# A change to a kernel

A Trainium2 kernel in Tile for eight cores. Each change is traced through the code before it is run; then its result is given, and at the end why.

## The inputs

From the reference program:

~~~python
kernel_name = 'mk_sandwich_d1_jaxref_r4_f5bb2b'
~~~

The reference program's inputs, by name, type and shape, before any split over the cores:

~~~text
L0_attn_x: bfloat16 [8, 512, 256]
L0_attn_Wqk_t: bfloat16 [256, 256]
L0_attn_Wv_t: bfloat16 [256, 256]
L0_attn_Wo_t: bfloat16 [256, 256]
L0_attn_tau_t: bfloat16 [16, 1, 1]
L0_attn_Wqk_c: bfloat16 [256, 256]
L0_attn_Wv_c: bfloat16 [256, 256]
L0_attn_Wo_c: bfloat16 [256, 256]
L0_attn_tau_c: bfloat16 [8, 1, 1]
L0_attn_ln1_w: bfloat16 [256]
L0_attn_ln1_b: bfloat16 [256]
L0_attn_ln2_w: bfloat16 [256]
L0_attn_ln2_b: bfloat16 [256]
L0_attn_gamma1: bfloat16 [256]
L0_attn_gamma2: bfloat16 [256]
L0_ffn_w_router: bfloat16 [256, 8]
L0_ffn_w1: bfloat16 [8, 256, 1024]
L0_ffn_b1: bfloat16 [8, 1024]
L0_ffn_w2: bfloat16 [8, 1024, 256]
L0_ffn_b2: bfloat16 [8, 256]
~~~

## The kernel

This version passes the check below. Parts that the changes do not touch are left out, as marked.

~~~python
import concourse.bass as bass
from concourse import mybir
from concourse.libnrt import TRN2_NUM_CORES_PER_NODE as NODE
from concourse.libnrt import PhysicalAddress, get_dma_mask_from_physical, logical_to_physical_core_id
BF = mybir.dt.bfloat16
F = mybir.dt.float32
U32 = mybir.dt.uint32
I16 = mybir.dt.int16
I32 = mybir.dt.int32
ET = mybir.EngineType
A = mybir.AluOpType
AF = mybir.ActivationFunctionType
X = mybir.AxisListType.X
EPS = 1e-5
RSQRT = AF.Abs_reciprocal_sqrt
T_RSQRT, T_EXP, T_GELU = "abs_reciprocal_sqrt_and_small", "exp_and_others", "gelu_apprx_tanh_and_others"
NSB = 8
WHY = "counts of this core's 512 tokens, bounded by construction"
def phys(logical, node):
    return logical_to_physical_core_id(logical, node, trn_type="TRN2")
def mask(src, dst, node):
    return get_dma_mask_from_physical(phys(src, node), phys(dst, node))
def input_shard_spec():
    return {"L0_attn_x": (("core_a", "core_b", "hbm"), None, None)}
def kernel(tc, ins, outs):
    nc = tc.nc
    def behind(inst, prev):
        tc.add_manual_dep(inst.ins, prev.ins.name, mybir.DependencyInfo(mybir.DependencyClass.NoSync, mybir.DependencyReason.DATA))
    with tc.tile_pool(name="cp", bufs=1) as cp, tc.tile_pool(name="sp", bufs=2) as sp:
        ap_cm = tc.tile_pool(name="ap", bufs=2)
        wp = ap_cm.__enter__()
        pp_cm = tc.tile_pool(name="pp", bufs=1, space=bass.MemoryType.PSUM)
        pp = pp_cm.__enter__()
        n_ps = [0]
        def big(dt=F):
            n_ps[0] += 1
            return pp.tile([128, 1024 if dt == F else 2048], dt, name=f"big{n_ps[0]}", tag="big", bufs=2)
        def one(tag, dt=F):
            n_ps[0] += 1
            return pp.tile([128, 512 if dt == F else 1024], dt, name=f"{tag}{n_ps[0]}", tag=tag, bufs=3 if tag == "sb" else 1)
        def mt(tag, dt=F):
            n_ps[0] += 1
            return mp.tile([128, 512 if dt == F else 1024], dt, name=f"m{tag}{n_ps[0]}", tag=tag, bufs=4)
        def sm(dt=F):
            return mt("s", dt)
        x = cp.tile([128, 4, 256], BF, name="x")
        xv = ins["L0_attn_x"][0].rearrange("(p t) d -> p t d", t=4)
        nc.sync.dma_start(out=x[:, 0:2, :], in_=xv[:, 0:2, :])
        nc.scalar.dma_start(out=x[:, 2:4, :], in_=xv[:, 2:4, :])
        rows1 = cp.tile([4, 128], BF, name="rows1")
        rows = cp.tile([84, 128], BF, name="rows")
        tau_b = cp.tile([128, 16], BF, name="tau_b")
        def loadw(name, dst):
            nc.sync.dma_start(out=dst, in_=ins[name].rearrange("(k p) e -> p k e", p=128))
        def loadrow(dst, name):
            nc.sync.dma_start(out=dst, in_=ins[name].rearrange("(k p) -> k p", p=128))
        wt = wp.tile([128, 2, 512], BF, name="wt", bufs=1)
# ... lines 58 to 62 left out
        wr = cp.tile([128, 2, 9], BF, name="wr")
        loadw("L0_ffn_w_router", wr[:, :, 0:8])
        gam = wp.tile([128, 2, 256], BF, name="gam", bufs=1)
        nc.sync.dma_start(out=gam[:, 0, :], in_=ins["L0_attn_gamma1"][:].partition_broadcast(128))
        wo_t = wp.tile([128, 2, 264], BF, name="wo_t", bufs=1)
        loadw("L0_attn_Wo_t", wo_t[:, :, 0:256])
        nc.sync.dma_start(out=gam[:, 1, :], in_=ins["L0_attn_gamma2"][:].partition_broadcast(128))
        wo_c = wp.tile([128, 2, 264], BF, name="wo_c", bufs=1)
        loadw("L0_attn_Wo_c", wo_c[:, :, 0:256])
        tauc_b = cp.tile([128, 8], BF, name="tauc_b")
# ... lines 73 to 77 left out
        wqk_c = wp.tile([128, 2, 256], BF, name="wqk_c", bufs=1)
        loadw("L0_attn_Wqk_c", wqk_c[:])
        wv_c = wp.tile([128, 2, 256], BF, name="wv_c", bufs=1)
        loadw("L0_attn_Wv_c", wv_c[:])
        w1 = cp.tile([128, 8, 2, 1024], BF, name="w1")
        w2 = cp.tile([128, 8, 8, 256], BF, name="w2")
# ... lines 84 to 86 left out
        ident = cp.tile([128, 128], BF, name="ident")
        epst = cp.tile([128, 1], F, name="epst")
        eps2 = cp.tile([128, 1], F, name="eps2")
        wrm = wp.tile([128, 512], BF, name="wrm", bufs=1)
        qA = wp.tile([128, 4, 16, 32], BF, name="qA", bufs=1)
        qB = wp.tile([128, 4, 16, 32], BF, name="qB", bufs=1)
        V = wp.tile([128, 4, 16, 17], BF, name="V", bufs=1)
        onesF = wp.tile([128, 128], F, name="onesF", bufs=1)
        cmask = wp.tile([128, 128], F, name="cmask", bufs=1)
        iota8 = cp.tile([128, 4, 8], F, name="iota8")
        utri = cp.tile([128, 128], BF, name="utri")
        onesB = cp.tile([128, 128], BF, name="onesB")
        iota1 = cp.tile([128, 512], I16, name="iota1")
        every = cp.tile([128, 8, 4, 256], BF, name="every")
        xg = cp.tile([128, 2, 2, 1024], BF, name="xg")
        yeb = [cp.tile([128, 2, 1024], BF, name=f"ye{i}") for i in range(2)]
        mv0 = cp.tile([128, 4, 2], F, name="mv0")
        r0 = cp.tile([128, 4, 1], F, name="r0")
        r1 = cp.tile([128, 4, 1], F, name="r1")
        nm1 = cp.tile([128, 4, 1], F, name="nm1")
        st16 = cp.tile([128, 16], F, name="st16")
        st16r = cp.tile([128, 16], F, name="st16r")
        vec1 = cp.tile([128, 4], F, name="vec1")
        vec = cp.tile([128, 84], F, name="vec")
        xh = wp.tile([128, 4, 256], BF, name="xh", bufs=1)
        xT = wp.tile([128, 2, 512], BF, name="xT", bufs=1)
        lnT = wp.tile([128, 2, 512], BF, name="lnT", bufs=1)
        sq_ = wp.tile([128, 4, 16, 16], F, name="sq_", bufs=1)
        q2 = cp.tile([128, 4, 16], F, name="q2")
        rem = cp.tile([128, 4, 16], F, name="rem")
        aT, bT = {}, {}
        bm = [wp.tile([128, 4, 512], BF, name=f"bm{i}", bufs=1) for i in range(2)]
        Xc = cp.tile([128, 4, 8], F, name="Xc")
        XR = cp.tile([128, 4, 8], F, name="XR")
        csb = cp.tile([128, 8], F, name="csb")
        tauc = cp.tile([128, 2], F, name="tauc")
        att = wp.tile([128, 4, 256], BF, name="att", bufs=1)
        wT = wp.tile([128, 2, 2, 256], BF, name="wT", bufs=1)
        nm0 = cp.tile([128, 4, 1], F, name="nm0")
        attT = wp.tile([128, 2, 512], BF, name="attT", bufs=1)
        Y = []
        def Yv(t, n=256):
            return Y[t][:, 0:n]
        def tsl(t):
            return slice(t * 128, t * 128 + 128)
        with tc.manual_schedule(engines={ET.PE, ET.DVE, ET.Activation, ET.Pool}):
            nc.scalar.preload_act_table_set(T_RSQRT)
            nc.vector.memset(wrm[:], 0.0)
            nc.gpsimd.memset(ident[:], 1.0)
            nc.gpsimd.affine_select(out=ident[:], in_=ident[:], compare_op=A.is_equal, fill=0.0, base=0,
                                    pattern=[[-1, 128]], channel_multiplier=1)
            nc.gpsimd.memset(epst[:], EPS)
# ... lines 139 to 147 left out
            def warm0(n, cols=512):
                for _ in range(n):
                    nc.tensor.matmul(scr[:, 0:cols], lhsT=wrm[:, 0:128], rhs=wrm[:, 0:cols], start=True, stop=True)
            def xTt(t):
                for k in range(2):
                    nc.tensor.transpose(xps[:, k * 512 + t * 128 : k * 512 + t * 128 + 128], x[:, t, k * 128 : k * 128 + 128], ident[:])
            warm0(5)
            sts = [sp.tile([128, 6], F, name="st", tag="st", bufs=4) for _ in range(4)]
# ... lines 156 to 172 left out
            nc.vector.scalar_tensor_tensor(out=nm1[:], in0=mv0[:, :, 0:1], scalar=-1.0, in1=r1[:], op0=A.mult, op1=A.mult)
            nc.tensor.transpose(vps[:, 0:4], rows1[:], ident[0:4, 0:4])
            warm0(2)
            for k in range(2):
                wv_ = wt[:, k, 0:256].rearrange("p (h d) -> p h d", d=16)
                nc.gpsimd.tensor_tensor(out=wv_, in0=wv_, in1=st16[:].unsqueeze(2).to_broadcast([128, 16, 16]), op=A.mult)
            for i, w in enumerate((wo_t, wo_c)):
                for k in range(2):
# ... lines 181 to 185 left out
            nc.vector.tensor_copy(out=vec1[:], in_=vps[:, 0:4])
            lq = [one("sb", BF), one("sb", BF), one("sb", BF), one("sa", BF)]
            lps = [[lq[0][:, 0:256], lq[1][:, 0:256]], [lq[2][:, 0:256], lq[3][:, 0:256]]]
            for h in range(2):
                for t in (2 * h, 2 * h + 1):
                    for k in range(2):
                        o = t % 2 * 128
                        nc.tensor.transpose(lps[h][k][:, o : o + 128], xh[:, t, k * 128 : k * 128 + 128], ident[:])
                hs = slice(256 * h, 256 * h + 256)
                nc.vector.tensor_scalar(out=lnT[:, 0, hs], in0=lps[h][0], scalar1=vec1[:, 0:1], scalar2=vec1[:, 2:3],
                                        op0=A.mult, op1=A.add)
                nc.scalar.activation(lnT[:, 1, hs], lps[h][1], AF.Identity, scale=vec1[:, 1:2], bias=vec1[:, 3:4])
                warm0(1)
            nc.scalar.preload_act_table_set(T_EXP)
            for k in range(2):
                nc.vector.tensor_copy(out=xT[:, k, :], in_=xps[:, k * 512 : k * 512 + 512])
            def proj(ps, w, n):
                for t in range(4):
                    for k in range(2):
                        nc.tensor.matmul(ps[:, t * n : t * n + n], lhsT=lnT[:, k, t * 128 : t * 128 + 128], rhs=w[:, k, :],
                                         start=k == 0, stop=k == 1)
            pjt = {}
            def pq(g):
                return pjt[g].rearrange("p (t h d) -> p t h d", t=4, d=16)
            def projq(g):
                proj(pjt[g], wt[:, :, 64 * g : 64 * g + 64], 64)
            def hsl(g):
                return slice(4 * g, 4 * g + 4)
            def qsum(g):
                nc.vector.reduce_sum(out=q2[:, :, hsl(g)], in_=sq_[:, :, hsl(g), :], axis=X)
            def qsplit(g, n=1):
                hs = slice(4 * g, 4 * g + 4 * n)
                def col(q, i):
                    return q[:, :, hs, i : i + 1].rearrange("p t h o -> p t (h o)")
                nc.vector.tensor_copy(out=col(qA, 16), in_=q2[:, :, hs])
                nc.vector.tensor_copy(out=col(qB, 19), in_=q2[:, :, hs])
                nc.vector.tensor_tensor(out=rem[:, :, hs], in0=q2[:, :, hs], in1=col(qA, 16), op=A.subtract)
                nc.vector.tensor_tensor(out=col(qA, 17), in0=q2[:, :, hs], in1=col(qA, 16), op=A.subtract)
                nc.vector.tensor_tensor(out=col(qB, 20), in0=q2[:, :, hs], in1=col(qA, 16), op=A.subtract)
                nc.vector.tensor_tensor(out=col(qA, 18), in0=rem[:, :, hs], in1=col(qA, 17), op=A.subtract)
                nc.vector.tensor_tensor(out=col(qB, 21), in0=rem[:, :, hs], in1=col(qA, 17), op=A.subtract)
            def abT(g, act):
                ps = [one("sb", BF), one("sb", BF)]
                for j, src in enumerate((qA, qB)):
                    for t in range(4):
                        nc.tensor.transpose(ps[j][:, t * 128 : t * 128 + 128],
                                            src[:, t, 4 * g : 4 * g + 4, :].rearrange("p h d -> p (h d)"), ident[:])
                aT[g] = wp.tile([128, 512], BF, name="aT", tag="aT")
                bT[g] = wp.tile([128, 512], BF, name="bT", tag="bT")
# ... lines 235 to 270 left out
            def sqp(g):
                nc.gpsimd.tensor_tensor(out=sq_[:, :, hsl(g), :], in0=qA[:, :, hsl(g), 0:16], in1=qA[:, :, hsl(g), 0:16], op=A.mult)
            sqp(1)
            nc.gpsimd.memset(bm[1][:], 0.0)
            NU = 24
            PS, E = {}, {}
# ... lines 277 to 292 left out
            def ex(u):
                w = 512 if u % 3 else 256
                ps = PS[u][:].rearrange("p (i n) -> p i n", i=2)
                E[u] = wp.tile([128, 2, w], BF, name="E", tag=f"E{w}", bufs=6 if u % 3 else 3)
                nc.scalar.activation(E[u][:], ps[:, :, 0:w], AF.Exp, scale=2.0)
            def up(pr_, i, jb, ib):
                n, o = ((1, 128 * ib), (2, 128 * ib - 128), (0, 128 * ib - 256), (2, 384))[jb]
                return E[3 * pr_ + n][:, i, o : o + 128]
            lowb = {}
            def T(u):
                pr_, n = divmod(u, 3)
                blocks = [(i, a, b) for i in range(2) for a, b in (((2, 3),), ((0, 1), (0, 2), (0, 3)), ((1, 2), (1, 3)))[n]]
                ps = one("sb", BF) if u < NU - 1 else sm(BF)
                w = len(blocks) * 128
                Lt = wp.tile([128, w], BF, name="Lt", tag=f"L{w}", bufs=3)
                for q, (i, a, b) in enumerate(blocks):
                    nc.tensor.transpose(ps[:, q * 128 : q * 128 + 128], up(pr_, i, a, b), ident[:])
                    lowb[pr_, i, b, a] = Lt[:, q * 128 : q * 128 + 128]
                nc.vector.tensor_copy(out=Lt[:], in_=ps[:, 0:w])
            avt = {}
            def AV(pr_, half):
# ... lines 314 to 328 left out
                rc = wp.tile([128, 4, 2, 1], F, name="rc", tag="rc")
# ... lines 330 to 333 left out
            def attT_(k):
                ps = sm(BF) if k else one("sb", BF)
                for t in range(4):
                    nc.tensor.transpose(ps[:, tsl(t)], att[:, t, k * 128 : k * 128 + 128], ident[:])
                nc.vector.tensor_copy(out=attT[:, k, :], in_=ps[:, 0:512])
            def yinit(t):
                Y.append(mt("Y"))
                nc.scalar.activation(Yv(t), x[:, t, :], AF.Identity, scale=r0[:, t, :], bias=nm0[:, t, :])
            def yacc(k, last=False):
                for t in range(4):
                    nc.tensor.matmul(Yv(t, 264), lhsT=attT[:, k, tsl(t)], rhs=wo_t[:, k, :], start=False, stop=last, skip_group_check=True)
            def chain(g):
                nc.vector.tensor_copy(out=qB[:, :, hsl(g), 0:16], in_=qA[:, :, hsl(g), 0:16])
                qsum(g)
                qsplit(g)
            def qnat(g):
                nc.vector.tensor_copy(out=qA[:, :, hsl(g), 0:16], in_=pq(g))
                sqp(g)
                nc.gpsimd.tensor_copy(out=qB[:, :, hsl(g), 0:16], in_=qA[:, :, hsl(g), 0:16])
# ... lines 353 to 398 left out
            def vecs():
                ps = one("sb", BF)
                nc.tensor.transpose(ps[:, 0:84], rows[:], ident[0:84, 0:84])
                nc.vector.tensor_copy(out=vec[:], in_=ps[:, 0:84])
# ... lines 403 to 421 left out
            for u in range(NU):
# ... lines 423 to 426 left out
                if u == NU - 1:
                    pp_cm.__exit__(None, None, None)
                    mp_cm = tc.tile_pool(name="mp", bufs=1, space=bass.MemoryType.PSUM, reuse_waits="tile")
# ... lines 430 to 445 left out
            gbw = sm()
            def warm(n, cols=512):
                for _ in range(n):
                    nc.tensor.matmul(gbw[:, 0:cols], lhsT=ident[:], rhs=wt[:, 0, 0:cols], start=True, stop=True, skip_group_check=True)
# ... lines 450 to 452 left out
        def lntiles(name):
            return (cp.tile([128, 4, 2], F, name="mv" + name), cp.tile([128, 4, 1], F, name="r" + name),
                    cp.tile([128, 4, 1], F, name="nm" + name))
        def bn(src, mv, t):
            st = sp.tile([128, 6], F, name="st", tag="st", bufs=4)
            nc.vector.bn_stats(out=st[:], in_=src)
            nc.vector.bn_aggr(out=mv[:, t, :], in_=st[:])
        def rs(h, r, var):
            hs = slice(2 * h, 2 * h + 2)
            nc.scalar.activation(r[:, hs, :], var[:, hs, :], RSQRT, bias=epst[:])
        def neg(h, nmr, mean, r):
            hs = slice(2 * h, 2 * h + 2)
            nc.vector.scalar_tensor_tensor(out=nmr[:, hs, :], in0=mean[:, hs, :], scalar=-1.0, in1=r[:, hs, :], op0=A.mult, op1=A.mult)
        lcT = wp.tile([128, 2, 512], BF, name="lcT", bufs=1)
        qc = wp.tile([128, 4, 256], BF, name="qc", bufs=1)
        GI = wp.tile([128, 2, 128], F, name="GI", bufs=1)
        vT = wp.tile([128, 2, 512], BF, name="vT", bufs=1)
        L = wp.tile([128, 2, 128], F, name="L", bufs=1)
        nmx = cp.tile([128, 2], F, name="nmx")
        Pc = wp.tile([128, 2, 128], BF, name="Pc", bufs=1)
        den = cp.tile([128, 2], F, name="den")
        PW = wp.tile([128, 2, 264], BF, name="PW", bufs=1)
        mv2, r2, nm2 = lntiles("2")
        mv3, r3, nm3 = lntiles("3")
        _, r4, nm4 = lntiles("4")
        lgs = wp.tile([128, 4, 8], F, name="lgs", bufs=1)
        mc = wp.tile([128, 4, 8], F, name="mc", bufs=1)
        mx = cp.tile([128, 4, 8], F, name="mx")
        mi = cp.tile([128, 4, 8], U32, name="mi")
        x1 = cp.tile([128, 4, 256], F, name="x1")
        zh = cp.tile([128, 4, 256], BF, name="zh")
        ss = cp.tile([128, 4, 2, 2, 8], BF, name="ss")
        sf = cp.tile([128, 4, 2, 8], F, name="sf")
        mif = cp.tile([128, 4, 2], F, name="mif")
        nmc = cp.tile([128, 4, 1], F, name="nmc")
        v4 = cp.tile([128, 4, 1], F, name="v4")
        pr = cp.tile([128, 4, 8], F, name="pr")
        ps_ = cp.tile([128, 4, 1], F, name="ps_")
        gw = cp.tile([128, 4, 2], F, name="gw")
        cnti = cp.tile([1, 32], I32, name="cnti")
        cntf = cp.tile([1, 32], F, name="cntf")
        gg = cp.tile([128, 4, 2], F, name="gg")
        sq = ss[:].rearrange("p t a j e -> p t a (j e)")
        def regs(lo, engines, mn, mx_):
            return nc.values_load_multi_w_load_instructions(cnti[0:1, lo : lo + 8], engines=engines, min_val=mn, max_val=mx_,
                                                            skip_runtime_bounds_check_because=WHY)[1]
        shp = {}
        def shapes(key, eng, et):
            vals = regs(8, [et], 1, 512)
            shp[key] = [eng.shape_register(e) for e in range(8)]
            for e0 in range(0, 8, 4):
                eng.move_shape(shp[key][e0 : e0 + 4], [[(1, vals[e])] for e in range(e0, e0 + 4)])
        ALL = {ET.PE, ET.DVE, ET.Activation}
        with tc.manual_schedule(engines=ALL):
            yacc(1, True)
            warm(5)
            def stats(mv):
                sts = [sp.tile([128, 6], F, name="st", tag="st", bufs=4) for _ in range(4)]
                for t, ag in ((0, ()), (1, (0, 1)), (2, ()), (3, ())):
                    nc.vector.bn_stats(out=sts[t][:], in_=Yv(t))
                    for a in ag:
                        nc.vector.bn_aggr(out=mv[:, a, :], in_=sts[a][:])
                return lambda: [nc.vector.bn_aggr(out=mv[:, a, :], in_=sts[a][:]) for a in (2, 3)]
            aggr23 = stats(mv2)
            rs(0, r2, mv2[:, :, 1:2])
            neg(0, nm2, mv2[:, :, 0:1], r2)
            aggr23()
            tpp = [sm(BF), sm(BF)]
            def norm2(t):
                if t % 2 == 0:
                    nc.vector.tensor_scalar(out=xh[:, t, :], in0=Yv(t), scalar1=mv2[:, t, 0:1], scalar2=r2[:, t, :],
                                            op0=A.subtract, op1=A.mult)
                else:
                    nc.scalar.activation(xh[:, t, :], Yv(t), AF.Identity, scale=r2[:, t, :], bias=nm2[:, t, :])
                for k in range(2):
                    nc.tensor.transpose(tpp[k][:, tsl(t)], xh[:, t, k * 128 : k * 128 + 128], ident[:])
            def evac2(h):
                nc.vector.tensor_scalar(out=lcT[:, 0, h * 256 : h * 256 + 256], in0=tpp[0][:, h * 256 : h * 256 + 256], scalar1=vec[:, 64:65],
                                        scalar2=vec[:, 66:67], op0=A.mult, op1=A.add)
                nc.scalar.activation(lcT[:, 1, h * 256 : h * 256 + 256], tpp[1][:, h * 256 : h * 256 + 256], AF.Identity, scale=vec[:, 65:66],
                                     bias=vec[:, 67:68])
            def qk2(h):
                qps = sm()
                for i in range(2):
                    for k in range(2):
                        nc.tensor.matmul(qps[:, i * 256 : i * 256 + 256], lhsT=lcT[:, k, tsl(2 * h + i)], rhs=wqk_c[:, k, :],
                                         start=k == 0, stop=k == 1)
                nc.vector.tensor_copy(out=qc[:, 2 * h : 2 * h + 2, :].rearrange("p t d -> p (t d)"), in_=qps[:])
            norm2(0)
            norm2(1)
            warm(1)
            rs(1, r2, mv2[:, :, 1:2])
            neg(1, nm2, mv2[:, :, 0:1], r2)
# ... lines 546 to 548 left out
            evac2(1)
            nc.scalar.preload_act_table_set(T_EXP)
            qk2(0)
            warm(1)
            qk2(1)
            gps = sm()[:, 0:256]
            for t in range(4):
                for m in range(2):
                    nc.tensor.matmul(gps[:, tsl(m)], lhsT=qc[:, t, tsl(m)], rhs=qc[:, t, tsl(m)], start=t == 0 and m == 0, stop=t == 3,
                                     skip_group_check=True)
            nc.vector.scalar_tensor_tensor(out=GI[:], in0=gps.rearrange("p (m c) -> p m c", m=2), scalar=-0.5,
                                           in1=ident[:].unsqueeze(1).to_broadcast([128, 2, 128]), op0=A.mult, op1=A.mult)
            vps = [sm(), sm()]
            for m in range(2):
                for k in range(2):
                    nc.tensor.matmul(vps[m][:], lhsT=wv_c[:, k, tsl(m)], rhs=lcT[:, k, :], start=k == 0, stop=k == 1)
                if m == 0:
                    nc.scalar.copy(out=vT[:, m, :], in_=vps[m][:])
                    nc.tensor.matmul(gps, lhsT=onesF[:], rhs=GI[:].rearrange("p m c -> p (m c)"), start=False, stop=True,
                                     skip_group_check=True)
            warm(6)
            for m in range(2):
                nc.vector.scalar_tensor_tensor(out=L[:, m, :], in0=gps[:, tsl(m)], scalar=tauc[:, m : m + 1], in1=cmask[:],
                                               op0=A.mult, op1=A.add)
            for m in range(2):
                nc.vector.tensor_reduce(out=nmx[:, m : m + 1], in_=L[:, m, :], axis=X, op=A.max, negate=True)
                nc.scalar.activation(Pc[:, m, :], L[:, m, :], AF.Exp, bias=nmx[:, m : m + 1], accum_out=den[:, m : m + 1])
            nc.scalar.copy(out=vT[:, 1, :], in_=vps[1][:])
            for m in range(2):
                nc.vector.reciprocal(out=den[:, m : m + 1], in_=den[:, m : m + 1])
                nc.vector.tensor_scalar(out=Pc[:, m, :], in0=Pc[:, m, :], scalar1=den[:, m : m + 1], scalar2=None, op0=A.mult)
                ps = sm()
                nc.tensor.matmul(ps[:, 0:264], lhsT=Pc[:, m, :], rhs=wo_c[:, m, :], start=True, stop=True)
                if m == 0:
                    nc.scalar.copy(out=PW[:, m, :], in_=ps[:, 0:264])
                else:
                    nc.vector.tensor_copy(out=PW[:, m, :], in_=ps[:, 0:264])
            nc.scalar.preload_act_table_set(T_RSQRT)
            warm(1)
            for m in range(2):
                for t in range(4):
                    nc.tensor.matmul(Yv(t, 264), lhsT=vT[:, m, tsl(t)], rhs=PW[:, m, :], start=False, stop=m == 1, skip_group_check=True)
            warm(13)
            sqd = wp.tile([128, 256], F, name="sqd", bufs=1)
            def x1u(t):
                nc.vector.scalar_tensor_tensor(out=x1[:, t, :], in0=Yv(t), scalar=r3[:, t, :], in1=x[:, t, :], op0=A.mult, op1=A.add)
            def sq4(t):
                nc.scalar.activation(sqd[:], x1[:, t, :], AF.Square, bias=nmc[:, t, :], accum_out=v4[:, t, :])
            def zh_(t):
                nc.scalar.activation(zh[:, t, :], x1[:, t, :], AF.Identity, scale=r4[:, t, :], bias=nm4[:, t, :])
            yr = sq_[:].rearrange("p t h d -> p t (h d)")
            def x1v(t):
                nc.scalar.activation(yr[:, t, :], Yv(t), AF.Identity, scale=r3[:, t, :])
                nc.gpsimd.tensor_tensor(out=x1[:, t, :], in0=yr[:, t, :], in1=x[:, t, :], op=A.add)
            def lg(t):
                nc.vector.scalar_tensor_tensor(out=lgs[:, t, :], in0=mc[:, t, :], scalar=r3[:, t, :], in1=Xc[:, t, :], op0=A.mult, op1=A.add)
# ... lines 605 to 616 left out
            neg(1, nm3, mv3[:, :, 0:1], r3)
            nc.vector.tensor_tensor(out=nmc[:], in0=nm3[:], in1=mv0[:, :, 0:1], op=A.subtract)
            x1v(2)
            x1v(3)
# ... lines 621 to 627 left out
            nc.vector.tensor_copy(out=mif[:], in_=mi[:, :, 0:2])
            ib = mif[:].unsqueeze(3).to_broadcast([128, 4, 2, 8])
            iota8b = iota8[:].unsqueeze(2).to_broadcast([128, 4, 2, 8])
            nc.vector.tensor_tensor(out=ss[:, :, 0, :, :], in0=iota8b, in1=ib, op=A.is_equal)
            nc.vector.tensor_tensor(out=ss[:, :, 1, :, :], in0=iota8b, in1=ib, op=A.is_gt)
            x1u(1)
            sq4(1)
            nc.scalar.activation(r4[:], v4[:], RSQRT, bias=epst[:], scale=1.0 / 256)
            pos = sm()
            pv = pos[:, 0:64].rearrange("p (t a) -> p t a", t=4)
            nc.tensor.matmul(pv, lhsT=utri[:], rhs=sq[:, :, 0, :], start=True, stop=False, skip_group_check=True)
            for i in range(1, 4):
                nc.tensor.matmul(pv[:, i:4, :], lhsT=onesB[:], rhs=sq[:, 0 : 4 - i, 0, :], start=False, stop=False, skip_group_check=True)
            for i in range(4):
                nc.tensor.matmul(pv, lhsT=onesB[:], rhs=sq[:, i, 1, :].unsqueeze(1).to_broadcast([128, 4, 16]), start=False, stop=i == 3,
                                 skip_group_check=True)
            pos2 = sm()
            for i in range(4):
                nc.tensor.matmul(pos2[:, 0:32], lhsT=onesB[:], rhs=ss[:, i].rearrange("p a j e -> p (a j e)"), start=i == 0, stop=i == 3)
            warm(6)
            nc.vector.tensor_tensor(out=sf[:].rearrange("p t j e -> p t (j e)"), in0=pv, in1=sq[:, :, 0, :], op=A.mult)
            nc.vector.reduce_sum(out=gg[:], in_=sf[:], axis=X)
            P = cp.tile([128, 2, 4, 512], BF, name="P", bufs=1)
            def P_(j, t):
                nc.vector.tensor_scalar(out=P[:, j, t, :], in0=iota1[:], scalar1=gg[:, t, j : j + 1], scalar2=None, op0=A.is_equal)
            P_(0, 0)
            nc.vector.tensor_tensor(out=pr[:], in0=mx[:], in1=mx[:, :, 0:1].to_broadcast([128, 4, 8]), op=A.subtract)
            P_(0, 1)
            nc.vector.tensor_tensor(out=nm4[:], in0=nmc[:], in1=r4[:], op=A.mult)
            nc.vector.tensor_tensor(out=pr[:], in0=pr[:], in1=r4[:].to_broadcast([128, 4, 8]), op=A.mult)
            P_(0, 2)
            P_(0, 3)
            zh_(0)
            zh_(1)
            for t in (2, 3):
                nc.vector.tensor_scalar(out=zh[:, t, :], in0=x1[:, t, :], scalar1=r4[:, t, :], scalar2=nm4[:, t, :], op0=A.mult, op1=A.add)
            nc.scalar.preload_act_table_set(T_EXP)
            nc.scalar.activation(pr[:], pr[:], AF.Exp)
            nc.vector.tensor_copy(out=cntf[:], in_=pos2[0:1, 0:32])
            nc.vector.tensor_tensor(out=cnti[:, 8:16], in0=cntf[:, 0:8], in1=cntf[:, 8:16], op=A.add)
            nc.vector.tensor_scalar(out=cnti[:, 8:16], in0=cnti[:, 8:16], scalar1=1.0, scalar2=None, op0=A.max)
            nc.vector.tensor_copy(out=cnti[:, 0:8], in_=cntf[:, 0:8])
            nc.vector.tensor_copy(out=cnti[:, 16:32], in_=cntf[:, 16:32])
            P_(1, 0)
            cA = regs(0, [ET.DVE], 0, 512)
            P_(1, 1)
            sA = regs(16, [ET.DVE], 0, 512)
            P_(1, 2)
            sB = regs(24, [ET.DVE], 0, 512)
            P_(1, 3)
            shapes("dve", nc.vector, ET.DVE)
            gh = cp.tile([128, 4, 2, 2], BF, name="gh")
            shapes("act", nc.scalar, ET.Activation)
        mp_cm.__exit__(None, None, None)
        ap_cm.__exit__(None, None, None)
        ap_cm = tc.tile_pool(name="fw", bufs=2, reuse_waits="tile")
        wp = ap_cm.__enter__()
        pp_cm = tc.tile_pool(name="fp", bufs=1, space=bass.MemoryType.PSUM, reuse_waits="tile")
        fp = pp_cm.__enter__()
        def ft(tag, bufs, dt=F):
            n_ps[0] += 1
            return fp.tile([128, 512 if dt == F else 1024], dt, name=f"f{n_ps[0]}", tag=tag, bufs=bufs)
        with tc.manual_schedule(engines=ALL):
            xes = {}
            def takeA(e):
                xes[e] = wp.tile([128, 2, 1024], BF, name="xe", tag="xe", bufs=3)
                nc.vector.tensor_copy(out=xes[e][:, :, 0:512], in_=xg[:, :, 0, bass.ds(sA[e], 512)])
            def takeB(e):
                nc.vector.tensor_copy(out=xes[e][:, :, bass.ds(cA[e], 512)], in_=xg[:, :, 1, bass.ds(sB[e], 512)])
            def take(e):
                takeA(e)
                takeB(e)
            gx = [ft("h", 4) for _ in range(4)]
            for j in range(2):
                for t in range(4):
                    for k in range(2):
                        nc.tensor.matmul(gx[2 * j + k][:], lhsT=zh[:, t, k * 128 : k * 128 + 128], rhs=P[:, j, t, :], start=t == 0, stop=t == 3)
                if j == 0:
                    nc.scalar.copy(out=xg[:, 1, 0, 0:512], in_=gx[1][:])
                    nc.scalar.preload_act_table_set(T_GELU)
                    nc.vector.tensor_copy(out=xg[:, 0, 0, 0:512], in_=gx[0][:])
                    takeA(0)
                else:
                    nc.scalar.copy(out=xg[:, 1, 1, 0:512], in_=gx[3][:])
                    nc.vector.tensor_copy(out=xg[:, 0, 1, 0:512], in_=gx[2][:])
            ptp = [ft("y", 2, BF), ft("y", 2, BF), ft("t", 2, BF), ft("t", 2, BF)]
            def ptt(q, b):
                for i in range(4):
                    sb = 2 * q + b
                    nc.tensor.transpose(ptp[q][:, b * 512 + i * 128 : b * 512 + i * 128 + 128],
                                        P[:, sb // 4, i, sb % 4 * 128 : sb % 4 * 128 + 128], ident[:])
            for q in range(2):
                ptt(q, 0)
                ptt(q, 1)
                if q == 1:
                    shapes("pe", nc.tensor, ET.PE)
        PT = wp.tile([128, NSB, 512], BF, name="PTs", bufs=1)
        yS = wp.tile([128, 2, 2, 1024], BF, name="yS", bufs=1)
        hTs, ypss = {}, {}
        def ffn1(e, m):
            if m == 0:
                hTs[e] = wp.tile([128, 8, 512], BF, name="hT", tag="hT", bufs=2)
            pe, ac = shp["pe"][e], shp["act"][e]
            ps = ft("h", 4)
            for k in range(2):
                nc.tensor.matmul(ps[:].shape_from_register(pe), lhsT=w1[:, e, k, m * 128 : m * 128 + 128],
                                 rhs=xes[e][:, k, 0:512].shape_from_register(pe), start=k == 0, stop=k == 1)
            return nc.scalar.activation(hTs[e][:, m, :].shape_from_register(ac), ps[:].shape_from_register(ac), AF.Gelu_apprx_tanh,
                                        bias=vec[:, e * 8 + m : e * 8 + m + 1])
        def ffn2(e, k, ms):
            if 0 in ms:
                ypss[e, k] = ft("y", 2)
            yps, pe, dv = ypss[e, k], shp["pe"][e], shp["dve"][e]
            for m in ms:
                nc.tensor.matmul(yps[:].shape_from_register(pe), lhsT=w2[:, e, m, k * 128 : k * 128 + 128],
                                 rhs=hTs[e][:, m, :].shape_from_register(pe), start=m == 0, stop=m == 7)
            if 7 in ms:
                nc.vector.tensor_scalar(out=yeb[e % 2][:, k, 0:512].shape_from_register(dv), in0=yps[:].shape_from_register(dv),
                                        scalar1=vec[:, 68 + e * 2 + k : 69 + e * 2 + k], scalar2=None, op0=A.add)
        def give(e, k0, k1):
            nc.vector.tensor_copy(out=yS[:, k0:k1, 0, bass.ds(sA[e], 512)], in_=yeb[e % 2][:, k0:k1, 0:512])
            nc.vector.tensor_copy(out=yS[:, k0:k1, 1, bass.ds(sB[e], 512)], in_=yeb[e % 2][:, k0:k1, bass.ds(cA[e], 512)])
        def pt(q):
            nc.vector.tensor_copy(out=PT[:, 2 * q : 2 * q + 2, :].rearrange("p s n -> p (s n)"), in_=ptp[q][:])
        wsl = wp.tile([128, NSB], F, name="wsl", bufs=1)
        ysb = wp.tile([128, NSB, 256], BF, name="ysb", bufs=1)
        mv5, r5, nm5 = lntiles("5")
        mine = wp.tile([128, 4, 256], BF, name="mine", bufs=1)
        f5 = wp.tile([128, 4, 256], F, name="f5", bufs=1)
        with tc.manual_schedule(engines=ALL):
            takeB(0)
            pt(0)
            pt(1)
            for m in range(8):
                ffn1(0, m)
                if m in (1, 3, 5, 6):
                    ptt(2 + m // 4, (m // 2 % 2) if m < 6 else 1)
            take(1)
            pt(2)
            pt(3)
            nc.vector.reduce_sum(out=ps_[:], in_=pr[:], axis=X)
            nc.vector.reciprocal(out=ps_[:], in_=ps_[:])
            nc.vector.tensor_tensor(out=gw[:], in0=pr[:, :, 0:2], in1=ps_[:].to_broadcast([128, 4, 2]), op=A.mult)
            nc.vector.tensor_copy(out=gh[:, :, :, 0], in_=gw[:])
            nc.vector.tensor_tensor(out=gh[:, :, :, 1], in0=gw[:], in1=gh[:, :, :, 0], op=A.subtract)
            for t in range(4):
                nc.gpsimd.tensor_scalar(out=x1[:, t, :], in0=x1[:, t, :], scalar1=nm3[:, t, :], scalar2=None, op0=A.add)
            for e in range(8):
                for s in range(8):
                    if e < 7:
                        last_gelu = ffn1(e + 1, s)
                    ffn2(e, s // 4, range(s % 4 * 2, s % 4 * 2 + 2))
                    if e == 7 and s == 3:
                        give(7, 0, 1)
                    if s == 0 and e < 6:
                        take(e + 2)
                if e == 1:
                    wps = ft("t", 2)
                    for sb in range(NSB):
                        for i in range(4):
                            nc.tensor.matmul(wps[:, sb * 2 : sb * 2 + 2], lhsT=P[:, sb // 4, i, sb % 4 * 128 : sb % 4 * 128 + 128],
                                             rhs=gh[:, i, sb // 4, :], start=i == 0, stop=i == 3)
                    nc.vector.reduce_sum(out=wsl[:], in_=wps[:, 0 : 2 * NSB].rearrange("p (s a) -> p s a", a=2), axis=X)
                give(e, 0 if e < 7 else 1, 2)
            rsq = nc.scalar.preload_act_table_set(T_RSQRT)
            behind(rsq, last_gelu)
            tps = [ft("h", 4, BF) for _ in range(4)] + [ft("t", 2, BF)]
            at = {sb: (tps[sb // 2], sb % 2 * 256) for sb in range(NSB - 1)}
            at[NSB - 1] = (tps[4], 0)
            for k in range(2):
                for sb in range(NSB):
                    o = at[sb][1] + k * 128
                    nc.tensor.transpose(at[sb][0][:, o : o + 128], yS[:, k, sb // 4, sb % 4 * 128 : sb % 4 * 128 + 128], ident[:])
            for sb in range(NSB):
                src, w_ = at[sb][0][:, at[sb][1] : at[sb][1] + 256], wsl[:, sb : sb + 1]
                if sb not in (2, 3, 6):
                    nc.vector.tensor_scalar(out=ysb[:, sb, :], in0=src, scalar1=w_, scalar2=None, op0=A.mult)
                else:
                    nc.scalar.activation(ysb[:, sb, :], src, AF.Copy, scale=w_)
            opss = []
            for t in range(4):
                ops = ft("y" if t < 2 else "t", 2)
                opss.append(ops)
                for sb in (0, 2, 1, 4, 3, 5, 6, 7):
                    nc.tensor.matmul(ops[:, 0:256], lhsT=PT[:, sb, t * 128 : t * 128 + 128], rhs=ysb[:, sb, :],
                                     start=sb == 0, stop=sb == NSB - 1)
            sts = {}
            def bn5(t):
                sts[t] = sp.tile([128, 6], F, name="st", tag="st", bufs=4)
                nc.vector.bn_stats(out=sts[t][:], in_=opss[t][:, 0:256])
            def ag5(t):
                nc.vector.bn_aggr(out=mv5[:, t, :], in_=sts[t][:])
                behind(nc.scalar.activation(r5[:, t, :], mv5[:, t, 1:2], RSQRT, bias=epst[:]), rsq)
            def sub5(t):
                nc.vector.tensor_scalar(out=f5[:, t, :], in0=opss[t][:, 0:256], scalar1=mv5[:, t, 0:1], scalar2=None, op0=A.subtract)
            def out5(t):
                nc.vector.scalar_tensor_tensor(out=mine[:, t, :], in0=f5[:, t, :], scalar=r5[:, t, :], in1=x1[:, t, :], op0=A.mult, op1=A.add)
            bn5(0)
            for t in range(4):
# ... lines 827 to 830 left out
                out5(t)
        with tc.collective(replica_groups=[list(range(8))], shared_outs=[every[:]], sems=4) as cc:
            cc.wait_entry_barrier(synchronizes=[every[:]])
            for arm in tc.SwitchCoreId([ET.Pool, ET.SP], n=2 * NODE):
                core, node = arm.logical % 8, arm.node_id_4
                base = arm.logical - core
# ... lines 837 to 843 left out
                    nc.sync.dma_start(out=o[:, 0, :], in_=mine[:, t, :])
                    cc.wait_inc(cc.sems[t], sum(mask(base + c, base, node).bit_count() for c in range(1, 8)), acquire=[every[:, 1:8, t]])
                    nc.sync.dma_start(out=o[:, 1:8, :], in_=every[:, 1:8, t, :])
        pp_cm.__exit__(None, None, None)
        ap_cm.__exit__(None, None, None)
~~~

## The check

Each version is built for the chip and then run in the instruction-level simulator with its race detector on. The run must end, and the outputs must be finite and agree with the reference within bounds. A version can fail by a data race, a semaphore race, a deadlock, NaN or inf, wrong values, a read of memory that it has not written, or a refusal by the build. The simulator fills memory that was never written with NaN and refuses most reads of bytes that still belong to an earlier tile. Tile gives a tile its slot at its first write; tiles of one tag take their slots in the order in which the code first writes them, while other ready work may be reordered; a deadlock over slots is found when the kernel is built.

## Change 1, to the kernel above

~~~diff
--- before.py
+++ after.py
@@ -97,6 +97,7 @@
         utri = cp.tile([128, 128], BF, name="utri")
         onesB = cp.tile([128, 128], BF, name="onesB")
         iota1 = cp.tile([128, 512], I16, name="iota1")
+        PT = cp.tile([128, NSB, 512], BF, name="PTs")
         every = cp.tile([128, 8, 4, 256], BF, name="every")
         xg = cp.tile([128, 2, 2, 1024], BF, name="xg")
         yeb = [cp.tile([128, 2, 1024], BF, name=f"ye{i}") for i in range(2)]
@@ -644,12 +645,16 @@
             pos2 = sm()
             for i in range(4):
                 nc.tensor.matmul(pos2[:, 0:32], lhsT=onesB[:], rhs=ss[:, i].rearrange("p a j e -> p (a j e)"), start=i == 0, stop=i == 3)
-            warm(6)
+            warm(3)
             nc.vector.tensor_tensor(out=sf[:].rearrange("p t j e -> p t (j e)"), in0=pv, in1=sq[:, :, 0, :], op=A.mult)
             nc.vector.reduce_sum(out=gg[:], in_=sf[:], axis=X)
             P = cp.tile([128, 2, 4, 512], BF, name="P", bufs=1)
             def P_(j, t):
                 nc.vector.tensor_scalar(out=P[:, j, t, :], in0=iota1[:], scalar1=gg[:, t, j : j + 1], scalar2=None, op0=A.is_equal)
+            ptp = {0: sm(BF), 1: sm(BF)}
+            def ptt1(sb, i):
+                nc.tensor.transpose(ptp[sb // 2][:, sb % 2 * 512 + i * 128 : sb % 2 * 512 + i * 128 + 128],
+                                    P[:, sb // 4, i, sb % 4 * 128 : sb % 4 * 128 + 128], ident[:])
             P_(0, 0)
             nc.vector.tensor_tensor(out=pr[:], in0=mx[:], in1=mx[:, :, 0:1].to_broadcast([128, 4, 8]), op=A.subtract)
             P_(0, 1)
@@ -657,86 +662,58 @@
             nc.vector.tensor_tensor(out=pr[:], in0=pr[:], in1=r4[:].to_broadcast([128, 4, 8]), op=A.mult)
             P_(0, 2)
             P_(0, 3)
+            for i in range(3):
+                for sb in range(4):
+                    ptt1(sb, i)
             zh_(0)
             zh_(1)
             for t in (2, 3):
                 nc.vector.tensor_scalar(out=zh[:, t, :], in0=x1[:, t, :], scalar1=r4[:, t, :], scalar2=nm4[:, t, :], op0=A.mult, op1=A.add)
             nc.scalar.preload_act_table_set(T_EXP)
             nc.scalar.activation(pr[:], pr[:], AF.Exp)
+            nc.scalar.preload_act_table_set(T_GELU)
+            for t in range(4):
+                P_(1, t)
             nc.vector.tensor_copy(out=cntf[:], in_=pos2[0:1, 0:32])
             nc.vector.tensor_tensor(out=cnti[:, 8:16], in0=cntf[:, 0:8], in1=cntf[:, 8:16], op=A.add)
             nc.vector.tensor_scalar(out=cnti[:, 8:16], in0=cnti[:, 8:16], scalar1=1.0, scalar2=None, op0=A.max)
             nc.vector.tensor_copy(out=cnti[:, 0:8], in_=cntf[:, 0:8])
             nc.vector.tensor_copy(out=cnti[:, 16:32], in_=cntf[:, 16:32])
-            P_(1, 0)
-            cA = regs(0, [ET.DVE], 0, 512)
-            P_(1, 1)
-            sA = regs(16, [ET.DVE], 0, 512)
-            P_(1, 2)
-            sB = regs(24, [ET.DVE], 0, 512)
-            P_(1, 3)
-            shapes("dve", nc.vector, ET.DVE)
             gh = cp.tile([128, 4, 2, 2], BF, name="gh")
-            shapes("act", nc.scalar, ET.Activation)
-        mp_cm.__exit__(None, None, None)
         ap_cm.__exit__(None, None, None)
         ap_cm = tc.tile_pool(name="fw", bufs=2, reuse_waits="tile")
         wp = ap_cm.__enter__()
-        pp_cm = tc.tile_pool(name="fp", bufs=1, space=bass.MemoryType.PSUM, reuse_waits="tile")
-        fp = pp_cm.__enter__()
-        def ft(tag, bufs, dt=F):
-            n_ps[0] += 1
-            return fp.tile([128, 512 if dt == F else 1024], dt, name=f"f{n_ps[0]}", tag=tag, bufs=bufs)
-        with tc.manual_schedule(engines=ALL):
-            xes = {}
-            def takeA(e):
-                xes[e] = wp.tile([128, 2, 1024], BF, name="xe", tag="xe", bufs=3)
-                nc.vector.tensor_copy(out=xes[e][:, :, 0:512], in_=xg[:, :, 0, bass.ds(sA[e], 512)])
-            def takeB(e):
-                nc.vector.tensor_copy(out=xes[e][:, :, bass.ds(cA[e], 512)], in_=xg[:, :, 1, bass.ds(sB[e], 512)])
-            def take(e):
-                takeA(e)
-                takeB(e)
-            gx = [ft("h", 4) for _ in range(4)]
-            for j in range(2):
-                for t in range(4):
-                    for k in range(2):
-                        nc.tensor.matmul(gx[2 * j + k][:], lhsT=zh[:, t, k * 128 : k * 128 + 128], rhs=P[:, j, t, :], start=t == 0, stop=t == 3)
-                if j == 0:
-                    nc.scalar.copy(out=xg[:, 1, 0, 0:512], in_=gx[1][:])
-                    nc.scalar.preload_act_table_set(T_GELU)
-                    nc.vector.tensor_copy(out=xg[:, 0, 0, 0:512], in_=gx[0][:])
-                    takeA(0)
-                else:
-                    nc.scalar.copy(out=xg[:, 1, 1, 0:512], in_=gx[3][:])
-                    nc.vector.tensor_copy(out=xg[:, 0, 1, 0:512], in_=gx[2][:])
-            ptp = [ft("y", 2, BF), ft("y", 2, BF), ft("t", 2, BF), ft("t", 2, BF)]
-            def ptt(q, b):
-                for i in range(4):
-                    sb = 2 * q + b
-                    nc.tensor.transpose(ptp[q][:, b * 512 + i * 128 : b * 512 + i * 128 + 128],
-                                        P[:, sb // 4, i, sb % 4 * 128 : sb % 4 * 128 + 128], ident[:])
-            for q in range(2):
-                ptt(q, 0)
-                ptt(q, 1)
-                if q == 1:
-                    shapes("pe", nc.tensor, ET.PE)
-        PT = wp.tile([128, NSB, 512], BF, name="PTs", bufs=1)
+        def ft(tag, dt=F):
+            return mt({"h": "Y"}.get(tag, "s"), dt)
+        xes = {}
+        def takeA(e):
+            xes[e] = wp.tile([128, 2, 1024], BF, name="xe", tag="xe", bufs=3)
+            nc.vector.tensor_copy(out=xes[e][:, :, 0:512], in_=xg[:, :, 0, bass.ds(sA[e], 512)])
+        def take(e):
+            takeA(e)
+            nc.vector.tensor_copy(out=xes[e][:, :, bass.ds(cA[e], 512)], in_=xg[:, :, 1, bass.ds(sB[e], 512)])
+        def xr(e, k):
+            return xes[e][:, k, 0:512] if e else xg[:, k, 0, 0:512]
+        def ptt(q, b):
+            if q not in ptp:
+                ptp[q] = ft("t", BF)
+            for i in range(4):
+                ptt1(2 * q + b, i)
         yS = wp.tile([128, 2, 2, 1024], BF, name="yS", bufs=1)
         hTs, ypss = {}, {}
         def ffn1(e, m):
             if m == 0:
                 hTs[e] = wp.tile([128, 8, 512], BF, name="hT", tag="hT", bufs=2)
             pe, ac = shp["pe"][e], shp["act"][e]
-            ps = ft("h", 4)
+            ps = ft("h")
             for k in range(2):
                 nc.tensor.matmul(ps[:].shape_from_register(pe), lhsT=w1[:, e, k, m * 128 : m * 128 + 128],
-                                 rhs=xes[e][:, k, 0:512].shape_from_register(pe), start=k == 0, stop=k == 1)
+                                 rhs=xr(e, k).shape_from_register(pe), start=k == 0, stop=k == 1)
             return nc.scalar.activation(hTs[e][:, m, :].shape_from_register(ac), ps[:].shape_from_register(ac), AF.Gelu_apprx_tanh,
                                         bias=vec[:, e * 8 + m : e * 8 + m + 1])
         def ffn2(e, k, ms):
             if 0 in ms:
-                ypss[e, k] = ft("y", 2)
+                ypss[e, k] = ft("y")
             yps, pe, dv = ypss[e, k], shp["pe"][e], shp["dve"][e]
             for m in ms:
                 nc.tensor.matmul(yps[:].shape_from_register(pe), lhsT=w2[:, e, m, k * 128 : k * 128 + 128],
@@ -755,21 +732,43 @@
         mine = wp.tile([128, 4, 256], BF, name="mine", bufs=1)
         f5 = wp.tile([128, 4, 256], F, name="f5", bufs=1)
         with tc.manual_schedule(engines=ALL):
-            takeB(0)
+            gx = [ft("h") for _ in range(4)]
+            def gather(j, t):
+                for k in range(2):
+                    nc.tensor.matmul(gx[2 * j + k][:], lhsT=zh[:, t, k * 128 : k * 128 + 128], rhs=P[:, j, t, :], start=t == 0, stop=t == 3)
+            gather(0, 0)
+            for sb in range(4):
+                ptt1(sb, 3)
+            for t in (1, 2, 3):
+                gather(0, t)
+            nc.vector.tensor_copy(out=xg[:, 0, 0, 0:512], in_=gx[0][:])
+            nc.scalar.copy(out=xg[:, 1, 0, 0:512], in_=gx[1][:])
+            shapes("act", nc.scalar, ET.Activation)
+            nc.vector.reduce_sum(out=ps_[:], in_=pr[:], axis=X)
+            cA = regs(0, [ET.DVE], 0, 512)
+            nc.vector.reciprocal(out=ps_[:], in_=ps_[:])
+            sA = regs(16, [ET.DVE], 0, 512)
+            nc.vector.tensor_tensor(out=gw[:], in0=pr[:, :, 0:2], in1=ps_[:].to_broadcast([128, 4, 2]), op=A.mult)
+            sB = regs(24, [ET.DVE], 0, 512)
+            nc.vector.tensor_copy(out=gh[:, :, :, 0], in_=gw[:])
+            shapes("dve", nc.vector, ET.DVE)
+            nc.vector.tensor_tensor(out=gh[:, :, :, 1], in0=gw[:], in1=gh[:, :, :, 0], op=A.subtract)
+            for t in range(3):
+                gather(1, t)
+            shapes("pe", nc.tensor, ET.PE)
+            ffn1(0, 0)
+            ffn1(0, 1)
+            gather(1, 3)
+            for k in range(2):
+                nc.vector.tensor_copy(out=xg[:, k, 1, 0:512], in_=gx[2 + k][:])
+            for m in range(2, 8):
+                ffn1(0, m)
+                if m in (4, 6):
+                    ptt(2, m // 2 - 2)
+            take(1)
             pt(0)
             pt(1)
-            for m in range(8):
-                ffn1(0, m)
-                if m in (1, 3, 5, 6):
-                    ptt(2 + m // 4, (m // 2 % 2) if m < 6 else 1)
-            take(1)
             pt(2)
-            pt(3)
-            nc.vector.reduce_sum(out=ps_[:], in_=pr[:], axis=X)
-            nc.vector.reciprocal(out=ps_[:], in_=ps_[:])
-            nc.vector.tensor_tensor(out=gw[:], in0=pr[:, :, 0:2], in1=ps_[:].to_broadcast([128, 4, 2]), op=A.mult)
-            nc.vector.tensor_copy(out=gh[:, :, :, 0], in_=gw[:])
-            nc.vector.tensor_tensor(out=gh[:, :, :, 1], in0=gw[:], in1=gh[:, :, :, 0], op=A.subtract)
             for t in range(4):
                 nc.gpsimd.tensor_scalar(out=x1[:, t, :], in0=x1[:, t, :], scalar1=nm3[:, t, :], scalar2=None, op0=A.add)
             for e in range(8):
@@ -781,17 +780,22 @@
                         give(7, 0, 1)
                     if s == 0 and e < 6:
                         take(e + 2)
-                if e == 1:
-                    wps = ft("t", 2)
-                    for sb in range(NSB):
-                        for i in range(4):
-                            nc.tensor.matmul(wps[:, sb * 2 : sb * 2 + 2], lhsT=P[:, sb // 4, i, sb % 4 * 128 : sb % 4 * 128 + 128],
-                                             rhs=gh[:, i, sb // 4, :], start=i == 0, stop=i == 3)
-                    nc.vector.reduce_sum(out=wsl[:], in_=wps[:, 0 : 2 * NSB].rearrange("p (s a) -> p s a", a=2), axis=X)
+                    if e == 1 and s < 4:
+                        if s == 0:
+                            wps = ft("t")
+                        for sb in (2 * s, 2 * s + 1):
+                            for i in range(4):
+                                nc.tensor.matmul(wps[:, sb * 2 : sb * 2 + 2], lhsT=P[:, sb // 4, i, sb % 4 * 128 : sb % 4 * 128 + 128],
+                                                 rhs=gh[:, i, sb // 4, :], start=i == 0, stop=i == 3)
+                        if s == 3:
+                            nc.vector.reduce_sum(out=wsl[:], in_=wps[:, 0 : 2 * NSB].rearrange("p (s a) -> p s a", a=2), axis=X)
                 give(e, 0 if e < 7 else 1, 2)
             rsq = nc.scalar.preload_act_table_set(T_RSQRT)
             behind(rsq, last_gelu)
-            tps = [ft("h", 4, BF) for _ in range(4)] + [ft("t", 2, BF)]
+            ptt(3, 0)
+            ptt(3, 1)
+            nc.scalar.copy(out=PT[:, 6:8, :].rearrange("p s n -> p (s n)"), in_=ptp[3][:])
+            tps = [ft("h", BF) for _ in range(4)] + [ft("t", BF)]
             at = {sb: (tps[sb // 2], sb % 2 * 256) for sb in range(NSB - 1)}
             at[NSB - 1] = (tps[4], 0)
             for k in range(2):
@@ -806,7 +810,7 @@
                     nc.scalar.activation(ysb[:, sb, :], src, AF.Copy, scale=w_)
             opss = []
             for t in range(4):
-                ops = ft("y" if t < 2 else "t", 2)
+                ops = ft("y")
                 opss.append(ops)
                 for sb in (0, 2, 1, 4, 3, 5, 6, 7):
                     nc.tensor.matmul(ops[:, 0:256], lhsT=PT[:, sb, t * 128 : t * 128 + 128], rhs=ysb[:, sb, :],
@@ -844,5 +848,5 @@
                     nc.sync.dma_start(out=o[:, 0, :], in_=mine[:, t, :])
                     cc.wait_inc(cc.sems[t], sum(mask(base + c, base, node).bit_count() for c in range(1, 8)), acquire=[every[:, 1:8, t]])
                     nc.sync.dma_start(out=o[:, 1:8, :], in_=every[:, 1:8, t, :])
-        pp_cm.__exit__(None, None, None)
+        mp_cm.__exit__(None, None, None)
         ap_cm.__exit__(None, None, None)
~~~

### Trace

1. The hunks in order.
   - `PT`, [128, 8, 512] bf16, moves from pool `fw` to pool `cp`: 8192 bytes per partition, now live beside pool `ap`.
   - `warm(6)` becomes `warm(3)`, and `ptp[0]`, `ptp[1]` come from tag `s` of `mp`. The 12 transposes for i = 0..2 follow the four `P_(0, t)`.
   - The GELU table load moves up, and the four `P_(1, t)` now precede the count copies. The register and shape loads leave this block.
   - `mp` stays open, pool `fp` goes, and `ft` maps "h" to tag `Y` and all else to `s`.
   - `takeB` is folded into `take`, and `takeA(0)` and `takeB(0)` go. `xr(e, k)` gives `xg[:, k, 0, 0:512]` for e = 0.
   - The last block gains the gathers and the register loads, with `ffn1(0, 0..7)` now around `gather(1, 3)`.
   - `wps` is spread over s = 0..3 of e = 1. `ptt(3)` and a ScalarE copy into `PT[:, 6:8]` move to the tail. `opss` all take tag `s`, and `mp` closes at the end.

2. Does `ptp` find slots in tag `s` (4 slots)? Live near there are `gbw`, `pos` and `pos2`. `gbw` ends with `warm(3)`, `pos` ends with the `sf` product, and `pos2` ends with the `cntf` copy. None of these reads waits for a `ptp` transpose, so two slots come free. Each `ptp` is 1024 bf16 = 2048 bytes, one bank, and block sb fills columns sb % 2 * 512 + i * 128, so 0..1023 at most. `ident` and `P` are both bf16, as is the transpose output.

3. Could tag `Y` (4 slots) stall? The four old `Y` tiles end with the `x1u`/`x1v` reads, traced on DVE and ScalarE before the gathers. `gx[0..3]` take them. `ffn1(0, 0)` wants a fifth tile and needs `gx[0]` or `gx[1]`, drained by the DVE and ScalarE copies to `xg[:, 0/1, 0]`. Those wait only for `gather(0, 0..3)`, which PE issues earlier. `ffn1(0, 1)` takes the other.
   `ffn1(0, 2)` may have to wait for the copy of `gx[2]`, which waits for `gather(1, 3)`, issued on PE just before it. No cycle arises.

4. Do the open accumulation groups in `gx[2]`, `gx[3]` suffer from `ffn1(0, 0)` starting between t = 2 and t = 3? The Trainium skill's PSUM page says a starting matmul clears bits over its whole bank. Each tile owns its own bank, and `ffn1` sits in other slots, so the partial sums survive. In `wps`, each column pair finishes its four matmuls before the next starts, and clearing bits leaves finished data intact.

5. Tag `s` later: `ptp[0]`, `ptp[1]`, `ptp[2]` and the first `ypss` make four. `pt(0..2)` drain the first three after `take(1)`, which needs only `xg` and `sA`, `sB`, `cA`, all loaded before it. At e = 1 the order is `ypss[1, 0]`, `wps`, `ypss[1, 1]`, with the earlier tiles drained by DVE. At the tail come `ypss[7, *]`, `ptp[3]`, `tps[4]` and `opss[0..3]`. The ScalarE copy drains `ptp[3]`, and the `ysb` row for sb 7 drains `tps[4]` before any `opss` can finish. This closes.

6. Register sources: `cnti` is written by DVE in the earlier block, and each `regs`/`shapes` load follows with Tile's dependence on `cnti`. `shapes("act")` precedes the first GELU, and `shapes("pe")` precedes `ffn1(0, 0)`. Closed.

7. Space, since `PT` now overlaps `ap`. Printed `cp` large tiles: `x` 2048, `w1` and `w2` 65536, `every` 16384, `xg` 8192, `yeb` 8192, `x1` 4096, `zh` 2048, `iota1` 1024, `P` 8192, `PT` 8192: 123904. Small ones add about 4484, and rounding to 32 bytes about 450. `ap`: the tiles through `rc` give 72960, and the later ones, `lcT` to `sqd`, 11040: 84000. `sp` adds 128.
   The total is near 212960, against 208 KiB = 212992, the approximate usable size on the Trainium skill's SBUF page. The margin is tens of bytes, and omitted lines could hold a tile. No printed line overflows it, so this stays a real risk, not a finding.

8. Who supplies expert 0's input? In the old code `takeA(0)` copied `xg[:, :, 0, sA[0]:]` and `takeB(0)` wrote `xg[:, :, 1, bass.ds(sB[0], 512)]` at column `cA[0]`. The buffer thus held first-choice tokens followed by second-choice tokens. Now `rhs=xr(e, k)` reads `xg[:, k, 0, 0:512]` for e = 0.
   The counts: `cnti[0:8]` are first-choice counts, and `cnti[8:16]` the totals that size the PE, ACT and DVE shapes. `cnti[16:24]` come from `is_gt`, so they are start offsets and sA[0] = 0.
   With, say, 64 first and 64 second choices, the shape is 128 columns. Columns 0..63 are right, but columns 64..127 of `xg[:, :, 0]` belong to tokens whose first choice is expert 1 or later.

9. Does another line place the second-choice columns? The new DVE copies write `xg[:, k, 1, 0:512]`, a different half. `take(1)` and later fill only `xes[1]` and up. `ffn1(0, 0)` and `ffn1(0, 1)` even issue before `gather(1, 3)` has run, so the second-choice data is not complete then. Nothing closes it.

10. The consumer: `give(0, 0, 2)` still copies `yeb[0][:, :, bass.ds(cA[0], 512)]` into `yS[:, :, 1, sB[0]...]`. Every token whose second choice is expert 0 therefore receives expert 0's output for some other token, weighted by its gate. `give(1)` starts at sB[1], after expert 0's columns, so they stay. All these values are finite, since `xg[:, :, 0, 0:512]` is fully written by the `gx` copies. Roughly one token in eight is affected, and the closing normalisation keeps the error at output scale.

11. Forecast: no slot cycle, unordered access or unwritten read shows. The missing second-choice half of expert 0 is certain on every schedule and yields finite wrong outputs. A refusal for space would come earlier but rests on an approximate limit and unseen lines, so it ranks second. Wrong values are expected.

Verdict before the run: it gives wrong values (chance of passing: 5 in 100).

### Result

The version was refused by the build.

~~~text
ValueError: Not enough space for pool "ap" with 82.03125 kb per partition, max_allocated=0 in MemoryType.SB. There was 81.90625 kb per partition left
Pool allocated at kernel.py:42
~~~

## Trying a fix

The message gives pool "ap" 82.03125 kb, which is 84000 bytes per partition, against 81.90625 kb left, which is 83872: 128 bytes short. Step 7 reached the same 84000 but took the shortage for a risk only. The new line `PT = cp.tile([128, NSB, 512], BF, name="PTs")` sets it off, since its 8192 bytes stay live beside "ap". Every write of `PT` comes after "ap" has closed and "fw" has opened, so it needs no place in `cp`; trimming another tile would leave that needless overlap. The repair must also supply expert 0's second-choice columns, the fault of steps 8 to 10: `xr(0, k)` reads first-choice columns only, and two `ffn1` calls precede `gather(1, 3)`. `take(0)` must stand after the `gx` copies and before `ffn1(0, 0)`.

~~~diff
--- before.py
+++ after.py
@@ -98,5 +98,4 @@
         onesB = cp.tile([128, 128], BF, name="onesB")
         iota1 = cp.tile([128, 512], I16, name="iota1")
-        PT = cp.tile([128, NSB, 512], BF, name="PTs")
         every = cp.tile([128, 8, 4, 256], BF, name="every")
         xg = cp.tile([128, 2, 2, 1024], BF, name="xg")
@@ -693,6 +692,4 @@
             takeA(e)
             nc.vector.tensor_copy(out=xes[e][:, :, bass.ds(cA[e], 512)], in_=xg[:, :, 1, bass.ds(sB[e], 512)])
-        def xr(e, k):
-            return xes[e][:, k, 0:512] if e else xg[:, k, 0, 0:512]
         def ptt(q, b):
             if q not in ptp:
@@ -700,4 +697,5 @@
             for i in range(4):
                 ptt1(2 * q + b, i)
+        PT = wp.tile([128, NSB, 512], BF, name="PTs", bufs=1)
         yS = wp.tile([128, 2, 2, 1024], BF, name="yS", bufs=1)
         hTs, ypss = {}, {}
@@ -709,5 +707,5 @@
             for k in range(2):
                 nc.tensor.matmul(ps[:].shape_from_register(pe), lhsT=w1[:, e, k, m * 128 : m * 128 + 128],
-                                 rhs=xr(e, k).shape_from_register(pe), start=k == 0, stop=k == 1)
+                                 rhs=xes[e][:, k, 0:512].shape_from_register(pe), start=k == 0, stop=k == 1)
             return nc.scalar.activation(hTs[e][:, m, :].shape_from_register(ac), ps[:].shape_from_register(ac), AF.Gelu_apprx_tanh,
                                         bias=vec[:, e * 8 + m : e * 8 + m + 1])
@@ -754,13 +752,11 @@
             shapes("dve", nc.vector, ET.DVE)
             nc.vector.tensor_tensor(out=gh[:, :, :, 1], in0=gw[:], in1=gh[:, :, :, 0], op=A.subtract)
-            for t in range(3):
+            for t in range(4):
                 gather(1, t)
             shapes("pe", nc.tensor, ET.PE)
-            ffn1(0, 0)
-            ffn1(0, 1)
-            gather(1, 3)
             for k in range(2):
                 nc.vector.tensor_copy(out=xg[:, k, 1, 0:512], in_=gx[2 + k][:])
-            for m in range(2, 8):
+            take(0)
+            for m in range(8):
                 ffn1(0, m)
                 if m in (4, 6):
~~~

Moving `PT` gives "ap" 8192 bytes more, where 128 were missing. Pool "fw" then needs 55328 bytes, well under the 84000 that "ap" needs. `take(0)` waits only for gathers and register loads placed before it, and three `xe` slots serve experts 0, 1 and 2 as in the passing kernel. Slots in tags `s` and `Y` still close. The remaining risk is that `mp` stays open while "ap" closes, and whatever the space refusal has hidden. Chance of passing: 80 in 100.

The patched version passed the check.

The pass confirms that space sufficed, not that the `take(0)` hunk was needed, for no run tested it alone; the version was not run on a chip. The patch cures the overflow. It gives up `PT` in `cp`, the direct read of `xg` for expert 0 and two `ffn1` calls ahead of `gather(1, 3)`. "waits only for gathers and register loads" omits the copies of the `gx` tiles into `xg`, which `take(0)` reads.

## Why change 1 failed

The rule is the allocator's and comes from the message: a pool's whole size must fit in what the open pools leave. The SBUF page of the Trainium skill gives only about 208 KiB as usable. Before the change `PT` was a tile of `fw`, which opens after `ap_cm.__exit__(None, None, None)` and can use that space again. No other edit of the change adds a tile to `cp` or `ap`.

On a chip. The build refuses this version, so no program exists and nothing reaches a chip.

The trace in hindsight. Step 7 had the right figure for `ap` but closed with "No printed line overflows it". It left tens of bytes from the terms "about 4484" and "about 450", unseen lines and an approximate limit, and at so thin a margin such a sum cannot clear the build. The message does not say which term was off. The printed `PT = cp.tile(...)` already showed 8192 new bytes at the point of greatest use.

Step 11 then ranked the build refusal second, although it comes before any run.

Steps 8 to 10 named a second fault, the missing second-choice columns of expert 0. The code bears them out, but no run showed it: the failing version never ran, and the patched version passed with both places mended.

To carry over. When a tile moves from a pool opened late to one open for the whole kernel, add its bytes to every pool it now overlaps. If the sum comes within rounding of the limit, rank a refusal by the build ahead of any fault that needs a run.
